# A change to a kernel

A Trainium2 kernel in raw Bass. Each change is traced through the code before it is run; then its result is given, and at the end why.

## The kernel

This version passes the check below. Parts that the changes do not touch are left out, as marked.

~~~python
from contextlib import ExitStack
import numpy as np
import concourse.bass as bass
from concourse import mybir
F32 = mybir.dt.float32
F32R = mybir.dt.float32r
ALU = mybir.AluOpType
ACT = mybir.ActivationFunctionType
AX = mybir.AxisListType.X
NB, C, T, V = 8, 64, 128, 64
D = 64
NTOK = 16
PATCH = 16
STEP = 8
S = V * NTOK
NT = S // 128
# ... lines 17 to 21 left out
CH = 512
QG = 4
SCALE = 1.0 / np.sqrt(D)
# ... lines 25 to 36 left out
def tower(nc, x, cls_tok, tok_W, WQ, WK, WV, Wr, br, W1, b1, g1, be1, m1, v1,
          W2, b2, g2, be2, m2, v2, Wo, bo, ident_in, dft_in, out):
    ctx = ExitStack()
    def sb(name, shape, dt=F32):
        return ctx.enter_context(nc.sbuf_tensor(name, shape, dt))
    def pb(name, shape, dt=F32):
        return ctx.enter_context(nc.psum_tensor(name, shape, dt))
    def sem(name):
        return ctx.enter_context(nc.semaphore(name))
    with ctx:
        XW = sb("XW", [128, NPAIR * (S + 128)])
        X1 = sb("X1", [128, 4096])
        X = [x_[:, 0:4096].rearrange("p (j r v) -> p j r v", j=16, r=4) for x_ in (XW, X1)]
        WB = XW[:, 0:4096].rearrange("p (e s) -> p e s", e=NEXP)
        Z = sb("Z", [128, S])
        Zv = Z[:, 0:CH].rearrange("p (v n) -> p v n", n=NTOK)
        H = sb("H", [128, NB, NT * D])
        xc = sb("xc", [128, NT, D])
        sq = sb("sq", [128, NT, D])
        e32 = [sb(f"e32_{i}", [128, NT, D]) for i in range(2)]
        gwp = sb("gwp", [128, QG, 2, 64])
        pick = sb("pick", [128, NPAIR, 2, D])
        bo2 = sb("bo2", [64, 2, D])
        xc2 = sb("xc2", [128, NT, D])
        e232 = sb("e232", [128, NT, D])
        facc = sb("facc", [128, 1, CH])
# ... lines 63 to 68 stand in the diff
        half_m = UT
        pv = sb("pv", [128, QG, D])
        ot = sb("ot", [128, QG, D])
        E2T = sb("E2T", [128, NB, CH])
        h1 = [h_.rearrange("p (c a s) -> p c a s", c=2, a=NPAIR)
              for h_ in (sb("h1", [128, 2 * NPAIR * CH])[:, :], X1[:, :])]
        t2b = sb("t2b", [128, NPAIR, CH])
        ident = sb("ident", [128, 128])
        dft = sb("dft", [128, NANG + len(PADF)])
        eye2 = sb("eye2", [128, D])
        Wef = sb("Wef", [128, 5, 2, D])
        A32 = sb("A32", [128, 2, D])
        AT32 = sb("AT32", [64, D])
        qkv = sb("qkv", [64, 3, D])
        WVT = sb("WVT", [128, D])
        e0B = sb("e0B", [128, D])
        c0B = sb("c0B", [128, D])
        c1B = sb("c1B", [128, D])
        e0T = sb("e0T", [64, 128])
        ag = sb("ag", [128, 2, D])
        agT = sb("agT", [128, 4])
        v0B = sb("v0B", [128, D])
        w00 = sb("w00", [128, 1])
        W1f = sb("W1f", [128, NEXP * D])
        W2f = sb("W2f", [128, NPAIR, D])
        Wof = sb("Wof", [128, NEXP, D])
        c2sel = sb("c2sel", [64, NEXP * 24])
        negc2 = sb("negc2", [128, NEXP])
        WrB = sb("WrB", [128, 2 * NEXP])
        brB = sb("brB", [128, NEXP])
        bn = sb("bn", [128, 5, 2, NPAIR])
        bnr = sb("bnr", [10 * NPAIR, 128])
        bn_s = sb("bn_s", [128, 2, NPAIR])
        bn_c = sb("bn_c", [128, 2, NPAIR])
        s1, c1 = bn_s[:, 0, :], bn_c[:, 0, :]
# ... lines 104 to 113 stand in the diff
        cst = sb("cst", [128, 16])
        gl9 = sb("gl9", [128, 9, NEXP])
        gw9 = sb("gw9", [128, 9, NEXP])
        gs9 = sb("gs9", [128, 3, 9])
        f64 = sb("f64", [64, 128])
        clsS = sb("clsS", [8, 16])
        h2c = sb("h2c", [8, D])
        ccx = sb("ccx", [8, D])
        e2c = sb("e2c", [8, D])
        e2cT = sb("e2cT", [64, 8])
        h1c = sb("h1c", [128, NPAIR, 8])
        t2c = sb("t2c", [64, NEXP, 8])
        yTc = sb("yTc", [64, 8])
        Oc = sb("Oc", [8, D])
        Hs = H[:, 2:8, :].rearrange("p b n -> p (b n)")
        dgs, s2B = Hs[:, 0:CH], Hs[:, CH:CH + NPAIR * D]
        EPs = EP[:, :, :].rearrange("p a n -> p (a n)")
        Wraw = EPs[:, 2496:2496 + NF * C].rearrange("p (f c) -> p f c", c=C)
        turn = EPs[:, 0:2496].rearrange("p (a d) -> p a d", d=D)
        sumO = xc2[:, 0:5, :]
        wT = EPs[:, 0:CH]
        wTc = EPs[0:NEXP, CH:CH + 128]
        e2tok = e232[:, :, :].rearrange("p (i c) d -> p c i d", c=2)
        O32 = [xc, xc2]
        t2 = [[PT[1][:, e, :] for e in range(NEXP)],
              [(EPs[:, CH * e:CH * e + CH] if e < 4 else t2b[:, e - 4, :]) for e in range(NEXP)]]
        yT = [UT, Z[:, 0:CH]]
        Sp = [pb(f"Sp{i}", [128, 2 * CH]) for i in range(2)]
        PTp = [pb(f"PTp{i}", [128, CH]) for i in range(2)]
        MM = pb("MM", [128, 2 * CH])
        M0, M1 = MM[:, 0:CH], MM[:, CH:2 * CH]
        L1p = [[Sp[i][:, CH * c:CH * c + CH] for c in range(2)] for i in range(2)]
        L2p = [[PTp[0][:, :], PTp[1][:, :]], L1p[0]]
        yP = [[M0, M1], L1p[1]]
        Q0, Q1 = L1p[1]
        ld_first, ld_w0, ld_w, ld_ffn, ld_bn, st_cls = (
            sem(n) for n in "ld_first ld_w0 ld_w ld_ffn ld_bn st_cls".split())
        ld_x = [sem(f"ld_x{q}") for q in range(2)]
        ld_xa = [sem(f"ld_xa{q}") for q in range(2)]
        eye2_done, turn_low, turn_high, turn_pad, wodd_ready, wevn_ready, odd_done = (
            sem(n) for n in "eye2_done turn_low turn_high turn_pad wodd_ready wevn_ready odd_done".split())
        y_ready, z_done, zt_ready, h_done = (
            sem(n) for n in "y_ready z_done zt_ready h_done".split())
        n1_sum, n1_mean, n1_cent, n1_sq, n1_ss, n1_var, n1_rstd = (
            sem(n) for n in "n1_sum n1_mean n1_cent n1_sq n1_ss n1_var n1_rstd".split())
        e_done, sr_ready, sr_done, r0_done = (
# ... lines 160 to 167 stand in the diff
        a0_done, ot_done, pv_done, pvs_done, h2_done = (
            sem(n) for n in "a0_done ot_done pv_done pvs_done h2_done".split())
        n2_sum, n2_mean, n2_cent, n2_sq, n2_ss, n2_var, n2_rstd = (
            sem(n) for n in "n2_sum n2_mean n2_cent n2_sq n2_ss n2_var n2_rstd".split())
        e2_done, facc_done, e2t_ready, e2t_done = (
            sem(n) for n in "e2_done facc_done e2t_ready e2t_done".split())
        passed_pool, passed_dve, passed_pe = (
            sem(n) for n in "passed_pool passed_dve passed_pe".split())
        l1_ready, h1_done, l2_ready, t_done = (
            sem(n) for n in "l1_ready h1_done l2_ready t_done".split())
        l3_ready, y_done, ysum_done, tr_ready, o_done, hw_done = (
            sem(n) for n in "l3_ready y_done ysum_done tr_ready o_done hw_done".split())
        oc_done = sem("oc_done")
        st_out = [sem(f"st_out{i}") for i in range(2)]
        once = {
            "pool_steps": """const_set const_set const_set const_set ag_z gwp_z bo_z wr_z u0_z pick_made pick_made pick_made c_var c_rstd bn_var bn_m bn_rstd bn_scale bn_ms bn_shift
                bn_c2z bn_diag bn_w2
                k_h1 k_h2 t_pvs k_var k_rstd t_varA t_rstdA t_varB t_rstdB c_t""".split(),
            "act_steps": """c_sq a_copied a_copied a_copied a_copied bn_Tc c_e0Tc
                bn_row bn_neg bn_neg bn_neg bn_neg bn_c2 bn_c2 c_ag c_ag c_vecc c_vecc
                k_exp k_sq t_u46c t_sqA t_u7c k_eTc q_cmc t_sqB q_exp q_wTa q_wTc q_bcc q_bcc q_bcc q_bcc c_y""".split(),
            "dve_steps": """c_sum c_mean c_cent wef_done wef_done wef_done c_ss c_e0 c_w00p c_w00
                bn_bo k_max k_max2 k_neg k_p0 k_tot k_rc k_a0 k_sum k_mean k_cent bn_bo k_ss
                t_sumA t_meanA t_centA t_h46 t_h46 t_h46 t_ssA k_e2 t_h7 t_meanB t_centB t_ssB t_e c_hs c_ha c_h1
                q_lga q_lgb q_mx q_sub c_m c_m q_sum q_rc q_w q_w q_wc q_wTd q_wbc""".split(),
            "pe_steps": """a_ready bn_T c_e0T bn_rows c_vec q_bo k_r0T q_bo t_u46 t_o46 t_u7 k_eT t_o7 c_l1 q_lf q_lg c_l2
                q_wT q_bc q_wb q_bc q_bc q_bc c_l3 c_tr""".split(),
        }
        pool_steps, act_steps, dve_steps, pe_steps = (sem(engine) for engine in once)
        def nth(step, n):
            engine, = (steps for steps in once.values() if step in steps)
            return [0, *(place + 1 for place, name in enumerate(engine) if name == step)][max(n, 0)]
        def up_to_last(batches):
            return min(batches, NB) if isinstance(batches, int) else batches
        def at(value):
            return max(value, 0) if isinstance(value, int) else value
# ... lines 204 to 207 left out
        def Hb(b, t0=0, n=NT):
            return H[:, bass.ds(b, 1), t0 * D:(t0 + n) * D].rearrange("p a (t d) -> p (a t) d", d=D)
        def chunks(t):
            if t < QG:
                return [(t, 0, t + 1)]
            return [(QG + 2 * (t - QG), 0, QG), (QG + 2 * (t - QG) + 1, QG, t - QG + 1)]
        NCH = 12
# ... lines 215 to 218 left out
        def place(t):
            return 2 * (t % QG) + t // QG
        block = ctx.enter_context(nc.Block())
        @block.sync
        def _(sp):
            sp.dma_start(ident[:, :], ident_in).then_inc(ld_first, 16)
# ... lines 225 to 233 left out
            def load_x(b, q):
                sp.wait_ge(y_ready, at(b - 1))
                for half in range(2):
                    src = x[bass.ds(b, 1), :, :, :].rearrange("a c (j h r) v -> (a c) j h (r v)", h=2, r=4)
# ... lines 238 to 259 left out
            def store(b, q):
                sp.wait_ge(o_done, at(b + 1))
                dst = out[bass.ds(b, 1), 1:1 + S, :].rearrange("a (t p) d -> p (a t) d", p=128)
# ... lines 263 to 272 left out
        def _(pool):
# ... lines 274 to 315 left out
            pool.tensor_tensor(dgs.rearrange("p (a n) -> p a n", a=NPAIR), bct(ident[:, :], NPAIR), bc(bn_s[:, 1, :], 128),
# ... lines 317 to 324 left out
            def tri(b, t):
                pool.wait_ge(exp_done, at(8 * b + t + 1))
                pool.sem_inc(passed_pool)
                blk_ = EP[:, t % 2, 128 * t:128 * t + 128]
                pool.affine_select(out=blk_, in_=blk_, compare_op=ALU.is_ge, fill=0.0, base=0,
                                   pattern=[[-1, 128]], channel_multiplier=1).then_inc(tri_done, 1)
            def add_rest(b, g):
                pool.wait_ge(a0_done, at(2 * b + g + 1))
                pool.sem_inc(passed_pool)
                pool.tensor_tensor(pv[:, :, :], bc(pz[:, 4, :], D), bct(v0B[:, :], QG), ALU.mult).then_inc(pv_done, 1)
# ... lines 335 to 350 left out
            def feat_sum(b):
# ... lines 352 to 355 left out
                pool.tensor_tensor(facc[:, :, :], facc[:, :, :], E2T[:, bass.ds(b, 1), :], ALU.add).then_inc(facc_done, 1)
# ... lines 357 to 384 left out
            def class_h():
                pool.wait_ge(dve_steps, nth("k_a0", 1))
                pool.tensor_tensor(ccx[:, :], v0B[0:8, :], clsS[:, 6:7].to_broadcast([8, D]), ALU.mult).then_inc(pool_steps, 1)
                pool.wait_ge(pool_steps, nth("k_h1", 1))
                pool.tensor_tensor(h2c[:, :], ccx[:, :], c0B[0:8, :], ALU.add).then_inc(pool_steps, 1)
            def class_rstd():
                pool.wait_ge(dve_steps, nth("k_ss", 1))
                pool.tensor_scalar(clsS[:, 10:11], clsS[:, 9:10], 1.0 / D, EPS_LN, ALU.mult, ALU.add).then_inc(pool_steps, 1)
                pool.wait_ge(pool_steps, nth("k_var", 1))
                pool.tensor_tensor(clsS[:, 11:12], clsS[:, 10:11], cst[0:8, 8:9], ALU.pow).then_inc(pool_steps, 1)
# ... lines 395 to 401 left out
            pool.tensor_tensor(pv[:, :, :], bc(pz[:, 4, :], D), bct(v0B[:, :], QG), ALU.mult).then_inc(pv_done, 1)
# ... lines 403 to 422 left out
        def _(act):
            def copy(dst, src):
                return act.activation(dst, src, ACT.Copy)
# ... lines 426 to 432 left out
            copy(sumO[:, 0:4, :], Sp[0][:, 0:4 * D].rearrange("p (r d) -> p r d", d=D)).then_inc(odd_done, 1)
            copy(sumO[64:128, 4, :], Sp[0][64:128, 4 * D:5 * D]).then_inc(odd_done, 1)
            act.wait_ge(dve_steps, nth("c_cent", 1))
            act.activation(e0B[:, :], c1B[:, :], ACT.Square).then_inc(act_steps, 1)
            act.wait_ge(pe_steps, nth("a_ready", 1))
            for i in range(2):
                copy(A32[:, i, :], M1[:, 0:D]).then_inc(act_steps, 1)
            copy(AT32[:, :], M1[0:64, D:2 * D]).then_inc(act_steps, 1)
            copy(WVT[:, :], M1[:, 2 * D:3 * D]).then_inc(act_steps, 1)
            def z_copy(b):
                act.wait_ge(y_ready, at(b + 1))
                act.wait_ge(zt_ready, at(b))
                copy(Zv, M0[:, :].rearrange("p (n v) -> p v n", n=NTOK)).then_inc(z_done, 1)
            def h_copy(b):
                act.wait_ge(zt_ready, at(b + 1))
                copy(Hb(b).rearrange("p (c i) d -> p c i d", c=2), M0[:, :].rearrange("p (i c d) -> p c i d", c=2, d=D))\
                    .then_inc(h_done, 1)
            def ln1_sq(b, q):
                act.wait_ge(n1_cent, at(b + 1))
                act.activation(sq[:, :, :], xc[:, :, :], ACT.Square).then_inc(n1_sq, 1)
            def et_copy(b, q):
                act.wait_ge(et_ready, at(b + 1))
                copy(eT[q][:, :], M1[:, :]).then_inc(et_done, 1)
# ... lines 456 to 462 stand in the diff
                    copy(G[q][:, 0:CH], M1[:, :]).then_inc(g0_done, 1)
                copy(G[q][:, CH:S], PTp[0][:, :]).then_inc(g1_done, 1)
                if not first:
                    copy(G[q][:, 0:CH], M1[:, :]).then_inc(g0_done, 1)
            def expo(b, q, t):
# ... lines 468 to 478 stand in the diff
                    g, tq = t // QG, t % QG
                    if tq == 0:
                        act.wait_ge(u_ready, at(2 * (b - 1) + g + 1))
                    copy(PT[g][:, k0:k0 + n, 128 * tq:128 * tq + 128],
                         PTp[i % 2][:, 0:128 * n].rearrange("p (k q) -> p k q", q=128)).then_inc(pt_done, 1)
            def u_copy(b, g):
                act.wait_ge(u_ready, at(2 * b + g + 1))
                act.wait_ge(o_ready, at(2 * b + g - 1))
                if g == 0:
                    act.wait_ge(pool_steps, nth("u0_z", 1))
                    copy(U2[0][0:64, :], M1[0:64, :]).then_inc(u_done, 1)
                    copy(U2[0][64:128, 128:CH], M1[64:128, 128:CH]).then_inc(u_done, 1)
                else:
                    copy(U2[1][:, :], M1[:, :]).then_inc(u_done, 1)
            def class_exp(b, g):
                act.wait_ge(p0_arg, at(2 * b + g + 1))
                act.activation(pz[:, 1, :], pz[:, 0, :], ACT.Exp).then_inc(p0_exp, 1)
            def ln2_sq(b):
                act.wait_ge(n2_cent, at(b + 1))
                act.wait_ge(e2t_ready, at(b))
                act.activation(e232[:, :, :], xc2[:, :, :], ACT.Square).then_inc(n2_sq, 1)
            def e2t_copy(b, bank):
                act.wait_ge(e2t_ready, at(b + 1))
                copy(E2T[:, bass.ds(b, 1), :], bank[:, :].unsqueeze(1)).then_inc(e2t_done, 1)
            def h1_first(p, c):
                act.wait_ge(l1_ready, 2 * p + c + 1)
                act.activation(h1[0][:, c, p, :], M0, ACT.Relu, bias=c1[:, p:p + 1], scale=s1[:, p:p + 1]).then_inc(h1_done, 1)
            z_copy(0)
            act.wait_ge(pe_steps, nth("bn_T", 1))
            copy(bn[:, :, :, :], M1[:, 320:360].rearrange("p (n l a) -> p n l a", n=5, l=2)).then_inc(act_steps, 1)
            h_copy(0)
            act.wait_ge(pe_steps, nth("c_e0T", 1))
            copy(e0T[:, :], M1[0:64, 3 * D:3 * D + 128]).then_inc(act_steps, 1)
            ln1_sq(0, 0)
            act.wait_ge(pe_steps, nth("bn_rows", 1))
            copy(s2B, Q0[:, 0:NPAIR * D]).then_inc(act_steps, 1)
            act.wait_ge(pool_steps, nth("bn_c2z", 1))
            for s, c2 in enumerate((Q0, Q1)):
                act.activation(negc2[0:64, s:NEXP:2], c2[0:64, 256:260], ACT.Copy, scale=-1.0).then_inc(act_steps, 1)
                act.activation(negc2[64:128, 1 - s:NEXP:2], c2[64:128, 256:260], ACT.Copy, scale=-1.0).then_inc(act_steps, 1)
            for s, c2 in enumerate((Q0[0:64, 256:260], Q1[0:64, 256:260])):
                copy(c2sel[:, 25 * s + 8::50], c2).then_inc(act_steps, 1)
# ... lines 521 to 524 left out
            for c in range(2):
                copy(agT[64 * c:64 * c + 64, 2 * c:2 * c + 2], Q0[64 * c:64 * c + 64, 384:386]).then_inc(act_steps, 1)
            copy(ag[:, :, :], Q0[:, 0:2 * D].rearrange("p (a d) -> p a d", a=2)).then_inc(act_steps, 1)
            copy(v0B[:, :], Q0[:, 2 * D:3 * D]).then_inc(act_steps, 1)
# ... lines 529 to 531 left out
            def body(b, q, first=False, last=False, y_next=True):
                late, end = 1 if first else 0, 1 if last else 0
                for t in range(NT):
# ... lines 535 to 556 left out
                    if not first:
# ... lines 558 to 569 left out
                        if t == 7 and last:
                            class_exp(b, 1)
                            e2t_copy(b - 1, M0)
# ... lines 573 to 580 left out
                    if t == 3 and last:
                        act.wait_ge(dve_steps, nth("k_neg", 1))
                        act.activation(clsS[:, 3:4], clsS[:, 2:3], ACT.Exp).then_inc(act_steps, 1)
            def h1_half(b, p, c):
                act.wait_ge(l1_ready, at(8 * b + 2 * p + c + 1))
                act.wait_ge(l2_ready, at(8 * (b - 1) + 2 * p - 6))
                act.activation(h1[b % 2][:, c, p, :], L1p[p % 2][c], ACT.Relu, bias=c1[:, p:p + 1],
                               scale=s1[:, p:p + 1]).then_inc(h1_done, 1)
# ... lines 589 to 604 left out
            copy(UT[:, 0:3 * 128], M1[:, 0:3 * 128]).then_inc(act_steps, 1)
# ... lines 606 to 608 left out
            copy(UT[:, 3 * 128:CH], M0[:, 0:128]).then_inc(act_steps, 1)
            h1_half(0, 3, 0)
            act.wait_ge(pe_steps, nth("k_eT", 1))
            copy(e2cT[:, :], PTp[0][0:64, 128:136]).then_inc(act_steps, 1)
            copy(f64[:, :], PTp[0][0:64, 144:272]).then_inc(act_steps, 1)
# ... lines 614 to 620 left out
            act.activation(gl9[:, :, :], gl9[:, :, :], ACT.Exp).then_inc(act_steps, 1)
            h1_pair(1, 3)
            act.wait_ge(pe_steps, nth("q_wT", 1))
            copy(wT[:, 0:256], M0[:, 0:256]).then_inc(act_steps, 1)
            copy(wTc[:, :], M0[0:NEXP, 256:384]).then_inc(act_steps, 1)
            for i in range(NPAIR):
                act.wait_ge(pe_steps, nth("q_bc", i + 1))
                copy(WB[:, 2 * i:2 * i + 2, :], Sp[i % 2][:, :].rearrange("p (e s) -> p e s", e=2)).then_inc(act_steps, 1)
            def y_copy(b):
                act.wait_ge(l3_ready, at(4 * b + 4))
                act.wait_ge(tr_ready, at(b - 1))
                copy(yT[b % 2][:, :], Q0 if b == NB - 1 else M1).then_inc(y_done, 1)
            act.wait_ge(pe_steps, nth("c_l3", 1))
            copy(yTc[:, :], M1[0:64, 128:136]).then_inc(act_steps, 1)
# ... lines 635 to 642 left out
        def _(dve):
            dve.wait_ge(ld_first, 32)
            dve.tensor_tensor(eye2[:, :], ident[:, 0:D], ident[:, D:2 * D], ALU.add).then_inc(eye2_done, 1)
# ... lines 646 to 650 left out
            dve.reduce_sum(st[:, 0, 0:1], c0B[:, :], AX).then_inc(dve_steps, 1)
# ... lines 652 to 657 left out
            sumE = Sp[0][:, CH:CH + 5 * D].rearrange("p (r d) -> p r d", d=D)
            dve.tensor_tensor(Wef[:, 0:4, 0, :], sumE[:, 0:4, :], sumO[:, 0:4, :], ALU.add).then_inc(dve_steps, 1)
            dve.tensor_tensor(Wef[:, 0:4, 1, :], sumE[:, 0:4, :], sumO[:, 0:4, :], ALU.subtract).then_inc(dve_steps, 1)
            dve.tensor_tensor(Wef[64:128, 4, 1, :], sumE[64:128, 4, :], sumO[64:128, 4, :], ALU.subtract).then_inc(dve_steps, 1)
            dve.wait_ge(act_steps, nth("c_sq", 1))
            dve.reduce_sum(st[:, 1, 0:1], e0B[:, :], AX).then_inc(dve_steps, 1)
            dve.wait_ge(pool_steps, nth("c_rstd", 1))
            dve.tensor_scalar(e0B[:, :], c1B[:, :], st[:, 3, 0:1], None, ALU.mult).then_inc(dve_steps, 1)
            def ln1_centre(b):
                dve.wait_ge(h_done, at(b + 1))
                dve.sem_inc(passed_dve)
                dve.reduce_sum(st[:, 0, :], Hb(b), AX).then_inc(n1_sum, 1)
                dve.wait_ge(n1_sum, at(b + 1))
                dve.tensor_scalar(st[:, 0, :], st[:, 0, :], -1.0 / D, None, ALU.mult).then_inc(n1_mean, 1)
                dve.wait_ge(n1_mean, at(b + 1))
                dve.tensor_tensor(xc[:, :, :], Hb(b), bc(st[:, 0, :], D), ALU.add).then_inc(n1_cent, 1)
            def ln1_ss(b, q):
                dve.wait_ge(n1_sq, at(b + 1))
                dve.reduce_sum(st[:, 1, :], sq[:, :, :], AX).then_inc(n1_ss, 1)
            def ln1_e(b, q):
                dve.wait_ge(n1_rstd, at(b + 1))
                dve.wait_ge(u_ready, at(2 * (b - 1)))
                dve.tensor_tensor(e32[q][:, :, :].rearrange("p (i c) d -> p c i d", c=2),
                                  xc[:, :, :].rearrange("p (c i) d -> p c i d", c=2),
                                  st[:, 3, :].rearrange("p (c i) -> p c i", c=2).unsqueeze(3).to_broadcast([128, 2, QG, D]),
# ... lines 683 to 708 stand in the diff
                dve.wait_ge(p0_exp, at(2 * b + g + 1))
                dve.scalar_tensor_tensor(out=pz[:, 2, :], in0=sr[q][:, g:NT:2, 0], scalar=0.0, in1=pz[:, 1, :],
                                         op0=ALU.not_equal, op1=ALU.mult).then_inc(p0_done, 1)
                dve.wait_ge(p0_done, at(2 * b + g + 1))
                dve.wait_ge(p_done, at(8 * b + 4 * g + 4))
                dve.scalar_tensor_tensor(out=pz[:, 3, :], in0=rsum[q][:, ts], scalar=EPS_SUM, in1=pz[:, 2, :],
                                         op0=ALU.add, op1=ALU.add).then_inc(tot_done, 1)
                dve.wait_ge(tot_done, at(2 * b + g + 1))
                dve.reciprocal(pz[:, 3, :], pz[:, 3, :]).then_inc(rinv_done, 1)
                dve.wait_ge(rinv_done, at(2 * b + g + 1))
                dve.wait_ge(pv_done, at(2 * b + g))
                dve.tensor_tensor(pz[:, 4, :], pz[:, 2, :], pz[:, 3, :], ALU.mult).then_inc(a0_done, 1)
            def o_norm(b, g):
                dve.wait_ge(o_ready, at(2 * b + g + 1))
                dve.wait_ge(h2_done, at(2 * b + g))
                dve.tensor_tensor(ot[:, :, :], M1[:, 0:QG * D].rearrange("p (t d) -> p t d", d=D), bc(pz[:, 3, :], D),
                                  ALU.mult).then_inc(ot_done, 1)
            def ln2_centre(b):
                dve.wait_ge(h2_done, at(2 * b + 2))
                dve.sem_inc(passed_dve)
                dve.reduce_sum(st2[:, 0, :], Hb(b), AX).then_inc(n2_sum, 1)
                dve.wait_ge(n2_sum, at(b + 1))
                dve.tensor_scalar(st2[:, 0, :], st2[:, 0, :], -1.0 / D, None, ALU.mult).then_inc(n2_mean, 1)
                dve.wait_ge(n2_mean, at(b + 1))
                dve.tensor_tensor(xc2[:, :, :], Hb(b), bc(st2[:, 0, :], D), ALU.add).then_inc(n2_cent, 1)
            def ln2_ss(b):
                dve.wait_ge(n2_sq, at(b + 1))
                dve.reduce_sum(st2[:, 1, :], e232[:, :, :], AX).then_inc(n2_ss, 1)
            def ln2_e(b):
                dve.wait_ge(n2_rstd, at(b + 1))
                dve.tensor_tensor(e2tok, xc2[:, :, :].rearrange("p (c i) d -> p c i d", c=2),
                                  st2[:, 3, :].rearrange("p (c i) -> p c i", c=2).unsqueeze(3).to_broadcast([128, 2, QG, D]),
                                  ALU.mult).then_inc(e2_done, 1)
            ln1_centre(0)
            ln1_ss(0, 0)
            ln1_e(0, 0)
            ln1_sr(0, 0)
# ... lines 746 to 754 stand in the diff
            def class_weight():
                dve.wait_ge(act_steps, nth("k_exp", 1))
                dve.scalar_tensor_tensor(out=clsS[:, 4:5], in0=w00[0:8, 0:1], scalar=0.0, in1=clsS[:, 3:4],
                                         op0=ALU.not_equal, op1=ALU.mult).then_inc(dve_steps, 1)
                dve.wait_ge(dve_steps, nth("k_p0", 1))
                dve.tensor_scalar(clsS[:, 5:6], clsS[:, 4:5], EPS_SUM, None, ALU.add).then_inc(dve_steps, 1)
                dve.wait_ge(dve_steps, nth("k_tot", 1))
                dve.reciprocal(clsS[:, 5:6], clsS[:, 5:6]).then_inc(dve_steps, 1)
                dve.wait_ge(dve_steps, nth("k_rc", 1))
                dve.tensor_tensor(clsS[:, 6:7], clsS[:, 4:5], clsS[:, 5:6], ALU.mult).then_inc(dve_steps, 1)
            def class_centre():
                dve.wait_ge(pool_steps, nth("k_h2", 1))
                dve.reduce_sum(clsS[:, 7:8], h2c[:, :], AX).then_inc(dve_steps, 1)
                dve.wait_ge(dve_steps, nth("k_sum", 1))
                dve.tensor_scalar(clsS[:, 8:9], clsS[:, 7:8], -1.0 / D, None, ALU.mult).then_inc(dve_steps, 1)
                dve.wait_ge(dve_steps, nth("k_mean", 1))
                dve.tensor_scalar(ccx[:, :], h2c[:, :], clsS[:, 8:9], None, ALU.add).then_inc(dve_steps, 1)
            def class_ss():
                dve.wait_ge(act_steps, nth("k_sq", 1))
                dve.reduce_sum(clsS[:, 9:10], e2c[:, :], AX).then_inc(dve_steps, 1)
            def body(b, q, first=False, last=False, y_next=True):
                late, end = 1 if first else 0, 1 if last else 0
# ... lines 777 to 831 left out
            dve.reduce_sum(w00[:, :], c1B[:, :], AX).then_inc(dve_steps, 1)
# ... lines 833 to 844 left out
            def last_ss(name, half):
                dve.wait_ge(act_steps, nth("t_sq" + name, 1))
                dve.reduce_sum(st2[:, 1, half], sq[:, half, :], AX).then_inc(dve_steps, 1)
            def last_add(t, o):
                dve.scalar_tensor_tensor(out=H[:, b, D * t:D * t + D], in0=o, scalar=pz[:, 3, t - QG:t - QG + 1],
                                         in1=H[:, b, D * t:D * t + D], op0=ALU.mult, op1=ALU.add,
                                         accum_out=st2[:, 0, t:t + 1]).then_inc(dve_steps, 1)
# ... lines 852 to 856 left out
            dve.reduce_sum(st2[:, 0, A], Hb(b, 0, QG), AX).then_inc(dve_steps, 1)
# ... lines 858 to 865 left out
            dve.tensor_scalar(e2c[:, :], ccx[:, :], clsS[:, 11:12], None, ALU.mult).then_inc(dve_steps, 1)
            dve.wait_ge(pe_steps, nth("t_o7", 1))
            last_add(NT - 1, M0[:, 128:128 + D])
# ... lines 869 to 877 left out
            dve.tensor_tensor(h1c[:, :, :], PTp[1][:, 352:384].rearrange("p (a n) -> p a n", n=8), bc(s1, 8), ALU.mult).then_inc(dve_steps, 1)
# ... lines 879 to 884 left out
            dve.scalar_tensor_tensor(out=gl9[:, :, :], in0=M0[:, 0:72].rearrange("p (t e) -> p t e", e=NEXP), scalar=1.0 / NB,
# ... lines 886 to 888 left out
            dve.scalar_tensor_tensor(out=gl9[:, 0:NT, :], in0=M0[:, 0:64].rearrange("p (t e) -> p t e", e=NEXP),
                                     scalar=1.0 / NB, in1=gl9[:, 0:NT, :], op0=ALU.mult, op1=ALU.add).then_inc(dve_steps, 1)
            dve.wait_ge(dve_steps, nth("q_lgb", 1))
            dve.reduce_max(gs9[:, 0, :], gl9[:, :, :], AX).then_inc(dve_steps, 1)
# ... lines 893 to 895 left out
            for s in range(2):
                dve.tensor_tensor(t2c[:, s:NEXP:2, :], (PTp[s][0:64, 0:32]).rearrange("p (a n) -> p a n", n=8),
                                  bc(negc2[0:64, s:NEXP:2], 8), ALU.max).then_inc(dve_steps, 1)
            dve.wait_ge(act_steps, nth("q_exp", 1))
            dve.reduce_sum(gs9[:, 1, :], gl9[:, :, :], AX).then_inc(dve_steps, 1)
# ... lines 901 to 929 left out
            dve.tensor_copy(wob[:, 0:NT, :].rearrange("p (c i) d -> p i c d", c=2), M0[:, :].rearrange("p (i c d) -> p i c d", c=2, d=D))
# ... lines 931 to 950 left out
        def _(pe):
            ON = dict(start=True, stop=True)
            def fold(c0, freqs):
                for f in freqs:
                    if f == 7:
                        pe.wait_ge(turn_high, 1)
                    for half in range(2):
                        a = (4 * half * f) % PATCH
                        ang = turn[:, a:a + 3 * f + 1:f, :] if f else bct(turn[:, 0, :], 4)
                        pe.matmul(Sp[0][64 * half:64 * half + 64, c0:c0 + 4 * D], Wraw[:, f, :], ang,
                                  start=(f == freqs[0]), stop=(f == freqs[-1]), skip_group_check=True)
            def fold_pad(c0, freqs):
                for f in freqs:
                    ins = pe.matmul(Sp[0][64:128, c0 + 4 * D:c0 + 5 * D], Wraw[:, f, :], turn[:, NANG + PADF.index(f), :],
# ... lines 965 to 973 left out
            def y_part(b, n, j0):
# ... lines 975 to 979 left out
                for c in range(2):
                    vs = slice(32 * c, 32 * c + 32)
                    rows = slice(64 * c, 64 * c + 64)
                    if n < 4:
                        pe.matmul(M0[rows, 32 * j0:32 * j0 + 256], Wef[:, n, 0, :], X[b][:, j0:j0 + 8, n, vs],
                                  start=(n == 0), stop=False, skip_group_check=True)
                    else:
                        j1 = min(j0 + 9, 16)
                        pe.matmul(M0[rows, 32 * j0:32 * (j1 - 1)], Wef[:, n - 4, 1, :], X[b][:, j0 + 1:j1, n - 4, vs],
# ... lines 989 to 991 left out
            def y_pad(q):
                for c in range(2):
                    ins = pe.matmul(M0[64 * c:64 * c + 64, CH - 32:CH], Wef[64:128, 4, 1, :], X[q][64:128, 15, 3, 32 * c:32 * c + 32],
                                    start=False, stop=True, skip_group_check=True)
                return ins
            def y_piece(b, q, n):
# ... lines 998 to 1000 left out
                for c in range(2):
                    vs = slice(32 * c, 32 * c + 32)
                    if n < 4:
                        pe.matmul(M0[64 * c:64 * c + 64, :], Wef[:, n, 0, :], X[q][:, :, n, vs],
                                  start=(n == 0), stop=False, skip_group_check=True)
                    else:
                        pe.matmul(M0[64 * c:64 * c + 64, 0:CH - 32], Wef[:, n - 4, 1, :], X[q][:, 1:16, n - 4, vs],
# ... lines 1008 to 1010 left out
            def z_turn(b):
                pe.wait_ge(z_done, at(b + 1))
                for i in range(QG):
                    ins = pe.transpose(M0[:, 128 * i:128 * i + 128], Z[:, 128 * i:128 * i + 128], ident[:, :])
                ins.then_inc(zt_ready, 1)
            def e_turn(b, q):
                pe.wait_ge(e_done, at(b + 1))
                pe.wait_ge(ot_done, at(2 * (b - 1)))
                for i in range(QG):
                    ins = pe.transpose(M1[:, 128 * i:128 * i + 128], e32[q][:, 2 * i:2 * i + 2, :], ident[:, :])
                ins.then_inc(et_ready, 1)
            def g_pair(b, q, late=0):
                pe.wait_ge(et_done, at(b + 1))
                pe.wait_ge(pt_done, at(NCH * (b - 1) + 3 + 2 * late))
                for c in range(2):
                    rows = slice(64 * c, 64 * c + 64)
                    ins = pe.matmul((M1, PTp[0])[c][:, :], A32[rows, :, :], eT[q][rows, :], **ON)
                ins.then_inc(g_ready, 1)
            def sr_turn(b, q, late=0):
                pe.wait_ge(pt_done, at(NCH * (b - 1) + 4 + 2 * late))
                for i in range(QG):
                    ins = pe.matmul(PTp[1][:, 384 + 4 * i:388 + 4 * i], eT[q][:, 128 * i:128 * i + 128], agT[:, :], **ON)
                ins.then_inc(sr_ready, 1)
            def score(b, q, t):
                if t < QG:
# ... lines 1036 to 1042 stand in the diff
                        rows = slice(64 * c, 64 * c + 64)
                        ins = pe.matmul(Sp[t % 2][64 * s:64 * s + 64, CH * c:CH * c + CH],
                                        G[q][rows, 128 * t + 64 * s:128 * t + 64 * s + 64], eT[q][rows, :], **ON)
                ins.then_inc(s_ready, 1)
            def p_turn(b, t, late=0):
                for i, k0, n in chunks(t):
                    pe.wait_ge(p_done, at(8 * b + t + 1))
                    pe.wait_ge(pt_done, at(NCH * b + i - 1))
                    if i == 1:
                        pe.wait_ge(sr_done, 1)
                    if i == 7 + 2 * late:
                        pe.wait_ge(sr_done, up_to_last(b + 2))
                    if i == QG + 2 * late:
# ... lines 1056 to 1062 stand in the diff
                    lo, hi = 128 * max(first, k - QG), 128 * last + 128
                    top = D if k % 4 in (1, 2) else 0
                    ins = pe.matmul(bank[top:top + D, c0 + lo - 128 * first:c0 + hi - 128 * first], e32[1][:, place(k), :],
                                    PT[1][:, k, lo:hi], start=(k < 2), stop=(k in ((4, 6) if last == 2 else (6, 7))),
                                    skip_group_check=True)
                ins.then_inc(pe_steps, 1)
            def u_group(b, q, g, lo=0, hi=None):
                nk = QG * (g + 1)
                hi = nk if hi is None else hi
                if lo == 0:
                    pe.wait_ge(pt_done, at(NCH * b + (NCH if g else QG)))
                    pe.wait_ge(ot_done, at(2 * b + g))
                    if g == 0:
                        pe.wait_ge(g0_done, up_to_last(b + 2))
                    else:
                        pe.wait_ge(e2t_done, at(b))
                for k in range(lo, hi):
                    q0 = 128 * max(0, k - QG * g)
                    top = D if k % 4 in (1, 2) else 0
                    half = slice(top, top + D)
                    ins = pe.matmul(M1[half, q0:CH], e32[q][:, place(k), :], PT[g][:, k, q0:CH],
                                    start=(k < 2), stop=(k >= nk - 2), skip_group_check=True)
                if hi == nk:
# ... lines 1086 to 1091 left out
            def e2_turn(b, bank):
                pe.wait_ge(e2_done, at(b + 1))
                for i in range(QG):
                    ins = pe.transpose(bank[:, 128 * i:128 * i + 128], e232[:, 2 * i:2 * i + 2, :], ident[:, :])
# ... lines 1096 to 1101 left out
            for row in (0, 64):
                pe.matmul(M1[row:row + 64, 0:D], qkv[:, 0, :], qkv[:, 1, :], **ON)
                ins = pe.matmul(M1[row:row + 64, 2 * D:3 * D], qkv[:, 2, :], ident[0:64, 0:64], **ON)
# ... lines 1105 to 1109 left out
            pe.transpose(M1[:, 320:360], bnr[:, :], ident[0:40, 0:40]).then_inc(pe_steps, 1)
# ... lines 1111 to 1113 left out
            pe.transpose(M1[0:64, 3 * D:3 * D + 128], e0B[:, :], ident[:, :]).then_inc(pe_steps, 1)
# ... lines 1115 to 1120 left out
            for c in range(2):
                for s in range(2):
                    rows = slice(64 * s, 64 * s + 64)
                    ins = pe.matmul((Q0, Q1)[s][64 * c:64 * c + 64, 256:260], ident[rows, rows], bn_c[rows, 1, :], **ON)
# ... lines 1125 to 1151 left out
            def layer1_first(p, c):
# ... lines 1153 to 1161 left out
                for s in range(2):
                    ins = pe.matmul(M0[64 * s:64 * s + 64, :], W1f[rows, 128 * p + 64 * s:128 * p + 64 * s + 64], E2T[rows, 0, :], **ON)
                ins.then_inc(l1_ready, 1)
            def body(b, q, first=False, last=False, y_next=True):
                late, end = 1 if first else 0, 1 if last else 0
                for t in range(NT):
# ... lines 1168 to 1195 left out
                    if t == 3 + late and not last:
                        g_pair(b + 1, 1 - q, late)
                    if t == 4 + late:
                        u_group(b, q, 0)
                    if t == 7 and not first and not last:
                        pe.wait_ge(ot_done, at(2 * b + 1))
                        if not y_next:
                            pe.wait_ge(dve_steps, nth("bn_bo", 1))
                        e2_turn(b - 1, M1)
                    if t in (2, 3) and not y_next:
                        layer1_first(end, t - 2)
                    if t == 5 and not y_next:
                        bias_rows(end)
                    if t in (4, 5) and last:
                        layer1_first(2, t - 4)
                    if t == 6 and last:
                        pe.wait_ge(h1_done, 6)
                        e2_turn(b - 1, M0)
                        pe.wait_ge(pt_done, NCH * b + 10)
                        pe.wait_ge(ot_done, 2 * b + 1)
                        pe.wait_ge(dve_steps, nth("bn_bo", 2))
                        u_last(0, 2, M1, 0)
# ... lines 1218 to 1224 stand in the diff
                body(2 * j + 2, 0)
            body(NB - 3, 1)
            body(NB - 2, 0, y_next=False)
            body(NB - 1, 1, last=True, y_next=False)
            b = NB - 1
            pe.wait_ge(pool_steps, nth("bn_w2", 1))
            def layer1(b, p):
                pe.wait_ge(e2t_done, at(b + 1))
                if b == 0 and p < 2:
                    pe.wait_ge(p_done, at(8 * NB - 1 + p))
                if (b, p) == (2, 0):
                    pe.wait_ge(act_steps, nth("q_bcc", 3))
                if (b, p) == (2, 1):
                    pe.wait_ge(act_steps, nth("q_bcc", 4))
                pe.wait_ge(h1_done, at(8 * b + 2 * p - 2))
                for s in range(2):
                    for c in range(2):
                        rows = slice(64 * c, 64 * c + 64)
                        ins = pe.matmul(L1p[p % 2][c][64 * s:64 * s + 64, :], W1f[rows, 128 * p + 64 * s:128 * p + 64 * s + 64],
                                        E2T[rows, b, :], **ON)
                        if s == 1:
                            ins.then_inc(l1_ready, 1)
# ... lines 1247 to 1286 left out
            def turn_out(b):
# ... lines 1288 to 1291 left out
                for i in range(QG):
                    ins = pe.transpose(yP[b // (NB - 1)][0][:, 128 * i:128 * i + 128], yT[b % 2][:, 128 * i:128 * i + 128], ident[:, :])
# ... lines 1294 to 1307 left out
            pe.wait_ge(pt_done, NCH * NB)
            pe.wait_ge(e2t_done, NB - 1)
            u_last(3, 3, M0, 0)
            layer1(0, 3)
            pe.wait_ge(dve_steps, nth("k_e2", 1))
            pe.transpose(PTp[0][0:64, 128:136], e2c[:, :], ident[0:8, 0:8])
            pe.matmul(PTp[0][0:64, 144:272], e2c[:, :], onesf[0:8, 0:128], **ON).then_inc(pe_steps, 1)
            pe.wait_ge(act_steps, nth("t_u7c", 1))
            pe.matmul(M0[:, 128:128 + D], UT[:, 3 * 128:CH], WVT[:, :], **ON).then_inc(pe_steps, 1)
            layer1(1, 0)
            pe.wait_ge(act_steps, nth("q_cmc", 1))
            for p in range(NPAIR):
                ins = pe.matmul(PTp[1][:, 352 + 8 * p:360 + 8 * p], W1f[0:64, 128 * p:128 * p + 128], e2cT[:, :], **ON)
# ... lines 1321 to 1324 left out
            for i in range(QG):
                pe.matmul(M0[:, 16 * i:16 * i + 16], facc[:, 0, 128 * i:128 * i + 128], WrB[:, :], **ON)
            pe.matmul(M0[:, 64:72], f64[:, :], WrB[0:64, 0:NEXP], **ON).then_inc(pe_steps, 1)
# ... lines 1328 to 1331 left out
            for i in range(QG):
                ins = pe.matmul(M0[:, 16 * i:16 * i + 16], E2T[:, b, 128 * i:128 * i + 128], WrB[:, :], **ON)
            ins.then_inc(pe_steps, 1)
            pe.wait_ge(dve_steps, nth("c_h1", 1))
            for p in range(NPAIR):
                for s in range(2):
                    rows = slice(64 * s, 64 * s + 64)
                    ins = pe.matmul(PTp[s][0:64, 8 * p:8 * p + 8], W2f[rows, p, :], h1c[rows, p, :], **ON)
# ... lines 1340 to 1343 left out
            for i in range(QG):
                pe.transpose((M0, M1)[i // 2][:, 128 * (i % 2):128 * (i % 2) + 128], gwp[:, i, :, :], ident[:, :])
            pe.wait_ge(dve_steps, nth("q_wc", 1))
            pe.transpose(M0[0:NEXP, 256:384], gw9[:, NT, :], ident[:, :]).then_inc(pe_steps, 1)
# ... lines 1348 to 1351 left out
            for i in range(QG):
                pe.matmul(M0[:, 128 * i:128 * i + 128], wT[0:64, 128 * i:128 * i + 128], bo2[:, :, :], **ON)
# ... lines 1354 to 1367 left out
            pe.transpose(M1[0:8, 192:192 + D], yTc[:, :], ident[0:64, 0:64]).then_inc(pe_steps, 1)
# ... lines 1369 to 1393 left out
_OUTS = [((NB, S + 1, D), 'float32')]
# ... lines 1395 to 1414 left out
~~~

## The check

Each version is built for the chip and then run in the instruction-level simulator with its race detector on. The run must end, and the outputs must be finite and agree with the reference within bounds. A version can fail by a data race, a semaphore race, a deadlock, NaN or inf, wrong values, a read of memory that it has not written, or a refusal by the build. The simulator fills memory that was never written with NaN and refuses most reads of bytes that still belong to an earlier tile. The race detector takes semaphore waits and drains, with what follows from them, as order. Queue order serves between TensorE's matmuls and transposes, except in the row-tile case below; on another engine it does not order a compute instruction's write after an earlier compute instruction's read, whatever the distance. It also counts as data races, when nothing orders them, two engines on one PSUM bank and 32-partition quadrant, reads included; two matmuls from different row tiles of one tiling mode into one bank and quadrant; and two Pool instructions in which different Q7 cores both read or both write the same 16 partitions, the cores being counted from each operand's start partition. A wait on an engine's compute instruction covers its earlier compute instructions. Most reads of SBUF or PSUM bytes last written under another tensor's name are refused, padding included.

## Change 1, to the kernel above

~~~diff
--- before.py
+++ after.py
@@ -63,6 +63,8 @@
         eT = [sb(f"eT{i}", [128, CH]) for i in range(2)]
         G = [sb(f"G{i}", [128, S]) for i in range(2)]
         EP = sb("EP", [128, 4, S])
+        SN = sb("SN", [128, 2, S])
+        W4 = [EP[:, 2, :], EP[:, 3, :], SN[:, 0, :], SN[:, 1, :]]
         PT = [sb(f"PT{g}", [128, 4 * (g + 1), CH]) for g in range(2)]
         UT = sb("UT", [128, CH])
         U2 = [sb("U0", [128, CH]), UT]
@@ -104,10 +106,9 @@
         onesf = sb("onesf", [128, 128])
         wob = sb("wob", [128, NT + 1, D])
         negm = [sb(f"negm{i}", [128, NT]) for i in range(2)]
-        rmax = sb("rmax", [128, NT])
         rsum = [sb(f"rsum{i}", [128, NT]) for i in range(2)]
         sr = [sb(f"sr{i}", [128, NT, 2]) for i in range(2)]
-        r0max = sb("r0max", [128, NB])
+        r0min = sb("r0min", [128, NB])
         st = sb("st", [128, 4, NT])
         st2 = sb("st2", [128, 4, NT])
         pz = sb("pz", [128, 5, QG])
@@ -160,8 +161,8 @@
             sem(n) for n in "e_done sr_ready sr_done r0_done".split())
         et_ready, et_done, g_ready, g0_done, g1_done = (
             sem(n) for n in "et_ready et_done g_ready g0_done g1_done".split())
-        s_ready, max_done, negm_done, exp_done, tri_done, p_done, pt_ready, pt_done = (
-            sem(n) for n in "s_ready max_done negm_done exp_done tri_done p_done pt_ready pt_done".split())
+        s_ready, negm_done, exp_done, tri_done, p_done, pt_ready, pt_done = (
+            sem(n) for n in "s_ready negm_done exp_done tri_done p_done pt_ready pt_done".split())
         u_ready, u_done, o_ready, p0_arg, p0_exp, p0_done, tot_done, rinv_done = (
             sem(n) for n in "u_ready u_done o_ready p0_arg p0_exp p0_done tot_done rinv_done".split())
         left_done = sem("left_done")
@@ -456,7 +457,8 @@
             def sr_copy(b, q):
                 act.wait_ge(sr_ready, at(b + 1))
                 act.wait_ge(a0_done, at(2 * (b - 1)))
-                copy(sr[q][:, :, :], PTp[1][:, 384:384 + 2 * NT].rearrange("p (t s) -> p t s", s=2)).then_inc(sr_done, 1)
+                act.activation(sr[q][:, :, :], PTp[1][:, 384:384 + 2 * NT].rearrange("p (t s) -> p t s", s=2), ACT.Copy,
+                               scale=-SCALE).then_inc(sr_done, 1)
             def g_copy(b, q, first=False):
                 act.wait_ge(g_ready, at(b + 1))
                 if first:
@@ -468,11 +470,11 @@
                 act.wait_ge(negm_done, at(8 * b + t + 1))
                 act.wait_ge(p_done, at(8 * b + t - 1))
                 n = 128 * t
-                act.activation(EP[:, t % 2, n:n + 128], Sp[t % 2][:, n:n + 128], ACT.Exp, bias=negm[q][:, t:t + 1],
-                               scale=SCALE).then_inc(exp_done, 1)
+                act.activation(EP[:, t % 2, n:n + 128], W4[t % 4][:, n:n + 128], ACT.Exp, bias=negm[q][:, t:t + 1],
+                               scale=-1.0).then_inc(exp_done, 1)
                 if t > 0:
-                    act.activation(EP[:, t % 2, 0:n], Sp[t % 2][:, 0:n], ACT.Exp, bias=negm[q][:, t:t + 1],
-                                   scale=SCALE).then_inc(left_done, 1)
+                    act.activation(EP[:, t % 2, 0:n], W4[t % 4][:, 0:n], ACT.Exp, bias=negm[q][:, t:t + 1],
+                                   scale=-1.0).then_inc(left_done, 1)
             def pt_copy(b, t):
                 for i, k0, n in chunks(t):
                     act.wait_ge(pt_ready, at(NCH * b + i + 1))
@@ -683,26 +685,24 @@
                                   ALU.mult).then_inc(e_done, 1)
             def ln1_sr(b, q):
                 dve.wait_ge(sr_done, at(b + 1))
-                dve.reduce_max(r0max[:, bass.ds(b, 1)], sr[q][:, :, 1], AX).then_inc(r0_done, 1)
+                dve.tensor_reduce(r0min[:, bass.ds(b, 1)], sr[q][:, :, 1], AX, ALU.min).then_inc(r0_done, 1)
             def smax(b, q, t):
                 dve.wait_ge(s_ready, at(8 * b + t + 1))
-                dve.reduce_max(rmax[:, t:t + 1], Sp[t % 2][:, :], AX).then_inc(max_done, 1)
-                dve.wait_ge(max_done, at(8 * b + t + 1))
-                dve.tensor_scalar(negm[q][:, t:t + 1], rmax[:, t:t + 1], sr[q][:, place(t), 0:1], -SCALE,
-                                  ALU.max, ALU.mult).then_inc(negm_done, 1)
+                dve.wait_ge(pt_ready, at(NCH * (b - 1) + 2 * t + 6 if t < 4 else NCH * b + t - 3))
+                dve.tensor_scalar(W4[t % 4], Sp[t % 2][:, :], -SCALE, sr[q][:, place(t), 0:1], ALU.mult, ALU.min,
+                                  accum_out=negm[q][:, t:t + 1]).then_inc(negm_done, 1)
             def mask(b, q, t):
                 dve.wait_ge(tri_done, at(8 * b + t + 1))
                 if t > 0:
                     dve.wait_ge(left_done, at(7 * b + t))
-                dve.wait_ge(pt_ready, at(NCH * b + (chunks(t - 1)[0][0] if t else -2)))
                 n = 128 * (t + 1)
-                dve.scalar_tensor_tensor(out=EP[:, 2 + t % 2, 0:n], in0=Sp[t % 2][:, 0:n], scalar=0.0, in1=EP[:, t % 2, 0:n],
+                dve.scalar_tensor_tensor(out=W4[t % 4][:, 0:n], in0=W4[t % 4][:, 0:n], scalar=0.0, in1=EP[:, t % 2, 0:n],
                                          op0=ALU.not_equal, op1=ALU.mult,
                                          accum_out=rsum[q][:, t:t + 1]).then_inc(p_done, 1)
             def class_arg(b, q, g):
                 ts = slice(QG * g, QG * g + QG)
                 dve.wait_ge(negm_done, at(8 * b + 4 * g + 4))
-                dve.scalar_tensor_tensor(out=pz[:, 0, :], in0=sr[q][:, g:NT:2, 0], scalar=SCALE, in1=negm[q][:, ts],
+                dve.scalar_tensor_tensor(out=pz[:, 0, :], in0=sr[q][:, g:NT:2, 0], scalar=-1.0, in1=negm[q][:, ts],
                                          op0=ALU.mult, op1=ALU.add).then_inc(p0_arg, 1)
             def p0_rest(b, q, g):
                 ts = slice(QG * g, QG * g + QG)
@@ -746,9 +746,9 @@
             smax(0, 0, 0)
             def class_max():
                 dve.wait_ge(pe_steps, nth("k_r0T", 1))
-                dve.reduce_max(clsS[:, 0:1], M0[0:8, 0:128], AX).then_inc(dve_steps, 1)
+                dve.tensor_reduce(clsS[:, 0:1], M0[0:8, 0:128], AX, ALU.min).then_inc(dve_steps, 1)
                 dve.wait_ge(dve_steps, nth("k_max", 1))
-                dve.tensor_scalar(clsS[:, 1:2], clsS[:, 0:1], w00[0:8, 0:1], -SCALE, ALU.max, ALU.mult).then_inc(dve_steps, 1)
+                dve.tensor_scalar(clsS[:, 1:2], w00[0:8, 0:1], -SCALE, clsS[:, 0:1], ALU.mult, ALU.min).then_inc(dve_steps, 1)
                 dve.wait_ge(dve_steps, nth("k_max2", 1))
                 dve.scalar_tensor_tensor(out=clsS[:, 2:3], in0=w00[0:8, 0:1], scalar=SCALE, in1=clsS[:, 1:2],
                                          op0=ALU.mult, op1=ALU.add).then_inc(dve_steps, 1)
@@ -1036,7 +1036,7 @@
                     pe.wait_ge(g0_done, at(b + 1))
                 else:
                     pe.wait_ge(g1_done, at(b + 1))
-                pe.wait_ge(p_done, at(8 * b + t - 1))
+                pe.wait_ge(negm_done, at(8 * b + t - 1))
                 pe.sem_inc(passed_pe)
                 for s in range(2):
                     for c in range(2):
@@ -1056,7 +1056,7 @@
                         pe.wait_ge(g1_done, up_to_last(b + 2))
                     for k in range(n):
                         ins = pe.transpose(PTp[i % 2][:, 128 * k:128 * k + 128],
-                                           EP[:, 2 + t % 2, 128 * (k0 + k):128 * (k0 + k) + 128], ident[:, :])
+                                           W4[t % 4][:, 128 * (k0 + k):128 * (k0 + k) + 128], ident[:, :])
                     ins.then_inc(pt_ready, 1)
             def u_last(first, last, bank, c0):
                 for k in range(QG + last + 1):
@@ -1218,7 +1218,7 @@
                     if t == 1 and last:
                         pe.wait_ge(r0_done, at(NB))
                         pe.wait_ge(h1_done, 2)
-                        pe.transpose(M0[0:8, 0:128], r0max[:, :], ident[:, :]).then_inc(pe_steps, 1)
+                        pe.transpose(M0[0:8, 0:128], r0min[:, :], ident[:, :]).then_inc(pe_steps, 1)
             body(0, 0, first=True)
             with pe.Fori(0, NB // 2 - 2) as j:
                 body(2 * j + 1, 1)
~~~

### Trace

1. The diff, hunk by hunk.
 - New `SN` [128,2,1024] fp32. `W4` holds four work slots: EP[2], EP[3], SN[0], SN[1].
 - `rmax` is dropped and `r0max` becomes `r0min`; semaphore `max_done` is dropped.
 - `sr_copy` scales by -SCALE.
 - `expo` reads `W4[t % 4]` instead of `Sp`, with scale -1.0.
 - `ln1_sr` takes a min.
 - `smax` becomes one `tensor_scalar` that writes W4 and, through `accum_out`, `negm`; it gains a `pt_ready` wait.
 - `mask` works in place on W4 and loses its `pt_ready` wait.
 - `class_arg` uses -1.0, and `class_max` uses min.
 - `score` waits on `negm_done` instead of `p_done`.
 - `p_turn` reads W4, and the class transpose reads `r0min`.

2. Space. Large tensors in bytes per partition: XW 18432, X1 16384, Z 4096, H 16384, xc+sq+e32 8192, gwp+pick+bo2 4608, xc2+e232+facc 6144, eT 4096, G 8192, EP 16384, SN 8192, PT 24576, UT+U0 4096, pv+ot 2048, E2T 16384, h1 16384, t2b 8192. These total 182784. The small ones (ident, dft, Wef, W1f, Wof, wob, f64 and the rest) add about 20.3 KB. The sum is near 203.1 KB, against 208 KiB (212992 B) that the Trainium skill's SBUF page gives as usable. About 9.8 KB stays free. It fits.

3. Are W4 slots safe to overwrite? The last reader of slot t%4 is the transpose in `p_turn` for step t-4, or for step t+4 of the batch before.
 - For t=4 the wait is NCH*b+1. Step 0 is chunk 0, so its count is 1: exact.
 - For t=7 the wait is NCH*b+4, and step 3 is chunk 3: exact.
 - For t=0, b=1 the wait is 6. `chunks(4)` gives chunks 4 and 5, count 6: exact.
 - For t=3 the wait is 12(b-1)+12, and step 7 holds chunks 10 and 11: exact.
 - For b=0, t<4 the value is at most 0, and `at` clamps it.

4. Other accesses to the old slot are the write by `smax(t-4)`, the two exps and the mask of t-4. The transposes waited on `p_done` for that mask. The mask waited on `tri_done`, which follows `exp_done`, and on `left_done` (7b+t). Thus `pt_ready` carries the order for all of them, including the DVE write after write.

5. Does the DVE read in `mask(t)` of W4 written by `smax(t)` rest on queue order? The skill's Vector page says same-engine read-after-write is not safe by itself. Here `tri_done` ← `exp_done` ← the ACT wait on `negm_done` 8b+t+1 gives the semaphore chain. The increment is on the instruction that writes both W4 and `negm`. The in-place mask reads and writes the same elements, step for step.

6. `expo` reads W4 after `negm_done` 8b+t+1, so all 1024 columns are written. It writes EP[t%2] after `p_done` 8b+t-1, which is the mask of t-2, the last reader of that slot. The left exp reads W4[0:n], and the mask overwrites it only after `left_done` 7b+t. At t=0 there is no left exp and no such wait is needed.

7. PSUM. After the change the scores in `Sp[t % 2]` have a single reader, `smax`. `score(t)` waits on `negm_done` 8b+t-1, which is count (t-2)+1. At t=2, b=0 this is 1, so smax(0) is finished. At b=1, t=0 it is 7, so step 6 is finished, and step 6 used Sp[0]. PE writes only the other pair of banks meanwhile. ACT and mask no longer touch Sp. `layer1` has a wait on `p_done` 8*NB-1+p only for b = 0 and p < 2, which no call in the tail has.

8. Does the weaker wait in `score` expose another reuse? G[q] and eT[q] are rewritten by ACT after `g_ready` or `et_ready`, PE increments issued after the older scores, whose completion they cover. `e_turn` waits on `ot_done`, `g_pair` on `et_done` and `pt_done`, and `u_group` on `g0_done`/`e2t_done`: each has its own wait. `sr[q]` is rewritten only after `a0_done` 2(b-1), after both groups of b-2. Any waiter on `passed_pe` stands in omitted lines.

9. Could the moved `pt_ready` wait block for ever? In the old code `score(t)` needed `p_done` of t-2, so `smax(t)` had to follow mask(t-2) on DVE. Old mask(t-2) waited on the count `chunks(t-3)[0][0]`. For t=4 that is 1, equal to the new wait. For t=7 it is `chunks(4)[0][0]`=4, equal. For t=0 the old mask(b-1,6) waited on 6, equal. For t=1, mask(b-1,7) waited on 8, equal. For t=2, mask(b,0) waited on 12b-2, equal to 12(b-1)+10. For t=3, mask(b,1) waited on 12b, equal. No wait is met earlier in DVE's stream than an equal one was, and PE's wait is relaxed. The cycle question closes.

10. First use of EP[2]. smax(0) now writes flat columns 2048 to 3071 earlier than the old mask did. `turn` ends at 2496 and `Wraw` begins there. Their printed readers are the fold matmuls. `s_ready` comes from a later TensorE instruction whose operands derive from those folds through Sp and Wef, so the reads are complete. `turn` is a view of EP, so the name is the same. SN is written in full by smax(2) and smax(3) before any read. Within `EP`, `t2[1]` and `wT` occupy only EP[0] and EP[1].

11. Arithmetic of the class paths. sr holds -SCALE·s0. `class_arg` gives SCALE·s0 + negm, as before. `p0_rest` tests only not_equal 0, which scaling keeps. r0min is the min of -SCALE·r, all eight columns filled before the transpose (`r0_done` at NB). `class_max` yields min(-SCALE·w00, clsS0), then +SCALE·w00: the same value as before. Its pointer scalar waits on `k_max`.

12. What does `smax` compute? The intent needs out = -SCALE·s, and negm = min over the row seeded with sr. That holds if, with `accum_out`, op1 is the reduction and scalar2 its seed. If min were applied elementwise to `out`, scores below s0 would be clamped, exps would be wrong, and an added accumulator would be wrong too. The Trainium skill does not say which form it is. The mask's accumulator shows a sum for `scalar_tensor_tensor`, a different instruction. The whole rewrite (expo's -1.0, mask's test of W4 against 0) is consistent only with the reduction reading. This stays open, leaning to the intended meaning. Operands are legal otherwise: one PSUM input, an SBUF pointer scalar, fp32 outputs in SBUF.

13. Under the intended meaning exp(-W4+negm) = exp(SCALE·s - max), matching the old form to rounding. W4≠0 exactly where s≠0, barring underflow.

14. Weighing. No race, cycle, stale read or overflow follows from the printed lines. The riskiest access is smax's overwrite of W4 under PE transposes, closed by `dve.wait_ge(pt_ready, ...)` with exact counts. The residual risk is the accumulator meaning, which would give wrong values. The forecast is a pass.

Verdict before the run: it passes the check (chance of passing: 80 in 100).

### Result

The version passed the check. It also gave the right result on a Trainium2 chip.

## Why change 1 passed

A near version failed with a data race:

~~~text
RaceCondition: Single-core race (core 0)
WRITE(SN) without proper synchronization with prior op READ(SN) which is DVE instruction #20, but this WRITE is only synchronized with DVE instructions through #18.
Prior Instruction I-1587 : DVE TensorScalarPtr wait:S[pt_ready]>=0 out=[dt.float32@EP_set+2048:[[4096, 128], [1, 128]], dt.float32@rsum0_set:[[8, 128], [1, 1]]] in=[dt.float32@SN_set:[[2048, 128], [1, 128]], 0, dt.float32@EP_set:[[4096, 128], [1, 128]]] op0=AluOpType.not_equal reverse0=False op1=AluOpType.mult reverse1=False apply_transpose=False is_tensor_scalar_addr=False is_scalar_tensor_tensor=True is_tensor_tensor_scan=False negate_second_output=False  update:S[p_done]++1
[cut]
~~~

From that version to this one (the hunks that bear on the fault; one other is left out):

~~~diff
--- before.py
+++ after.py
@@ -65,4 +65,5 @@
         EP = sb("EP", [128, 4, S])
         SN = sb("SN", [128, 2, S])
+        W4 = [EP[:, 2, :], EP[:, 3, :], SN[:, 0, :], SN[:, 1, :]]
         PT = [sb(f"PT{g}", [128, 4 * (g + 1), CH]) for g in range(2)]
         UT = sb("UT", [128, CH])
@@ -688,5 +689,6 @@
             def smax(b, q, t):
                 dve.wait_ge(s_ready, at(8 * b + t + 1))
-                dve.tensor_scalar(SN[:, t % 2, :], Sp[t % 2][:, :], -SCALE, sr[q][:, place(t), 0:1], ALU.mult, ALU.min,
+                dve.wait_ge(pt_ready, at(NCH * (b - 1) + 2 * t + 6 if t < 4 else NCH * b + t - 3))
+                dve.tensor_scalar(W4[t % 4], Sp[t % 2][:, :], -SCALE, sr[q][:, place(t), 0:1], ALU.mult, ALU.min,
                                   accum_out=negm[q][:, t:t + 1]).then_inc(negm_done, 1)
             def mask(b, q, t):
@@ -694,7 +696,6 @@
                 if t > 0:
                     dve.wait_ge(left_done, at(7 * b + t))
-                dve.wait_ge(pt_ready, at(NCH * b + (chunks(t - 1)[0][0] if t else -2)))
                 n = 128 * (t + 1)
-                dve.scalar_tensor_tensor(out=EP[:, 2 + t % 2, 0:n], in0=SN[:, t % 2, 0:n], scalar=0.0, in1=EP[:, t % 2, 0:n],
+                dve.scalar_tensor_tensor(out=W4[t % 4][:, 0:n], in0=W4[t % 4][:, 0:n], scalar=0.0, in1=EP[:, t % 2, 0:n],
                                          op0=ALU.not_equal, op1=ALU.mult,
                                          accum_out=rsum[q][:, t:t + 1]).then_inc(p_done, 1)
@@ -1056,5 +1057,5 @@
                     for k in range(n):
                         ins = pe.transpose(PTp[i % 2][:, 128 * k:128 * k + 128],
-                                           EP[:, 2 + t % 2, 128 * (k0 + k):128 * (k0 + k) + 128], ident[:, :])
+                                           W4[t % 4][:, 128 * (k0 + k):128 * (k0 + k) + 128], ident[:, :])
                     ins.then_inc(pt_ready, 1)
             def u_last(first, last, bank, c0):
~~~

The easiest thing to break was reuse of a score slot by DVE itself. In the near version `smax` wrote `SN[:, t % 2, :]` two steps after `mask` read the same slot. `smax` waited only on `s_ready`, and `score` behind it waits on `negm_done` at `8 * b + t - 1`, which covers `smax(t-2)` but not `mask(t-2)`.

The message shows this. I-1587 is the mask of b=0, t=0: input SN offset 0, output EP+2048, `rsum0`, 128 columns. The write is not named. Only `smax` writes `SN` in the printed near lines, and the next one into slot 0 is `smax(0, 0, 2)`. The deciding rule comes from the stated check: queue order on DVE does not order a write after an earlier read.

Now `smax` writes `W4[t % 4]`, so step 2 is the first write of SN slot 0. After mask(2), which rewrites it in place, its next writer is `smax` of step 6, behind `pt_ready` 3. Chunk 2 is step 2's transpose, and `p_turn` issued it only after `p_done` reached 3, that is, after mask(2). The wait therefore covers the PE read and the DVE mask. The exps are covered too, through `tri_done` and `left_done`. Across batches, t=0 to 3 wait for 12(b-1)+6, 8, 10 and 12, the exact ends of steps 4 to 7. Masking in place makes the mask's old `pt_ready` wait needless.

The trace in hindsight. The forecast was right. Steps 3 and 4 decided it: exact `pt_ready` counts, and the chain through `p_done` that orders the next DVE write after the mask. Step 5 closed the read-after-write inside one step.

Step 7 has a false phrase, "ACT and mask no longer touch Sp". The mask does not, but ACT still reads `Sp`, among other places, in the `sumO` and `WB` copies and, through `L1p`, in `h1_half`; only `expo` stopped. The conclusion about the score phase stands.

Step 12 was left as a guess on `accum_out`. The pass settles it: the form used gives the right values, on the chip too. Step 2's 182784 recounts correctly, but the small-tensor figure rests partly on left-out sizes; the build took the kernel.

To carry over. When a wait for a buffer's consumer is weakened so that a producer can run ahead, check that the next write of each slot is still ordered, by a wait or an explicit drain, after every last reader, including a reader on the writer's own DVE queue.
